# A change to a kernel

A Trainium2 kernel in raw Bass. Each change is traced through the code before it is run; then its result is given, and at the end why.

## The inputs

The reference program's inputs, by name, type and shape:

~~~text
x: float32 [32, 128, 128]
ctx_1024: float32 [32, 128, 128]
L0_xattn_Wq: float32 [128, 128]
L0_xattn_bq: float32 [128]
L0_xattn_Wk: float32 [128, 128]
L0_xattn_bk: float32 [128]
L0_xattn_Wv: float32 [128, 128]
L0_xattn_bv: float32 [128]
L0_xattn_Wo: float32 [128, 128]
L0_xattn_bo: float32 [128]
L0_ffn_conf_w: float32 [8, 128]
L0_ffn_conf_b: float32 [8]
L0_ffn_gate_w: float32 [8, 512, 128]
L0_ffn_up_w: float32 [8, 512, 128]
L0_ffn_down_w: float32 [8, 128, 512]
L0_ffn_wealth: float32 [8]
~~~

## The kernel

This version passes the check below. Parts that the changes do not touch are left out, as marked.

~~~python
from contextlib import ExitStack
import concourse.bass as bass
from concourse import mybir
ALU = mybir.AluOpType
ACT = mybir.ActivationFunctionType
# ... lines 6 to 12 stand in the diff
def attention_moe_kernel(nc, x, ctx_in, Wq, bq, Wk, bk, Wv, bv, Wo, bo,
                         conf_w, conf_b, gate_w, up_w, down_w, wealth, out):
    NB, L, D = x.shape
    E, I, _ = gate_w.shape
    H, HD = 16, D // 16
    UB = 4
    UNITS = NB // UB
    UT = UB * L
    CH = 64
    NCH = UB * L // CH
# ... lines 23 to 28 stand in the diff
            return ctx.enter_context(nc.sbuf_tensor(name, shape, dt))
        def sem(name):
            return ctx.enter_context(nc.semaphore(name))
        ident = sb("ident", [P, P])
# ... lines 33 to 36 left out
        ones = sb("ones", [P, P])
# ... lines 38 to 40 left out
        iota8 = sb("iota8", [P, E])
# ... lines 42 to 44 left out
        bq_one, bk_one = sb("bq_one", [P, 1]), sb("bk_one", [P, 1])
# ... lines 46 to 49 left out
        x_all = sb("x_all", [P, NB, P])
# ... lines 51 to 68 left out
        rZ = [sb(f"rZ{i}", [P, UT]) for i in range(2)]
        Pm = sb("Pm", [P, 4, UT])
        oT = sb("oT", [P, UT])
        stats2 = sb("stats2", [P, UB, 6])
# ... lines 73 to 82 stand in the diff
        top = sb("top", [P, UB, 8])
# ... lines 84 to 99 stand in the diff
        const_dve = sem("const_dve")
# ... lines 101 to 134 left out
        stats2_done = sem("stats2_done")
        mv2_done = sem("mv2_done")
        ve2_done = sem("ve2_done")
        rstd2_done = sem("rstd2_done")
# ... lines 139 to 146 stand in the diff
        router = sem("router")
# ... lines 148 to 170 stand in the diff
                run(i * 2 + 1, 1)
                run(i * 2 + 2, 0)
            run(UNITS - 1, (UNITS - 1) % 2)
        class Units:
            def __init__(self, engine, body):
# ... lines 176 to 181 stand in the diff
            return isinstance(u, int) and u == UNITS - 1
        @block.sync
        def _(sp):
            def load_unit(u, par):
                if not (isinstance(u, int) and u < 2):
                    sp.wait_ge(x_loaded[par], 16 * ((u - par) // 2) if isinstance(u, int) else 16 * (u // 2))
# ... lines 188 to 204 left out
            for dst, src in ((bq_c, bq), (bk_c, bk)):
                sp.dma_start(dst[:], src.unsqueeze(1)).then_inc(const_loaded, 16)
# ... lines 207 to 209 left out
            with sp.Fori(0, (UNITS - 2) // 2) as i:
# ... lines 211 to 221 stand in the diff
            def made(ins):
                ins.then_inc(const_made, 1)
                n_made[0] += 1
                pool.wait_ge(const_made, n_made[0])
# ... lines 226 to 234 left out
            ones_h = ones[:, 0:H].rearrange("p (r j) -> p r j", r=RG)
            made(pool.affine_select(headsel[:], ones_h, [[-4 * HD, RG], [-HD, 4]], ALU.is_ge, 0.0, base=0, channel_multiplier=1))
            made(pool.affine_select(headsel[:], headsel[:], [[4 * HD, RG], [HD, 4]], ALU.is_ge, 0.0, base=HD - 1, channel_multiplier=-1))
            bd = blockdiag[:].rearrange("p (h k) -> p h k", h=H)
# ... lines 239 to 245 stand in the diff
                pool.wait_ge(ve_done, u + 1)
                pool.tensor_tensor(rs[:], ve[:], minus_half[:], ALU.pow).then_inc(rs_done, 1)
            def front(u):
                rstd(mv1_done, mv1, ve1, ve1_done, rstd1, rstd1_done, u)
# ... lines 250 to 269 stand in the diff
                act.wait_ge(w_ps, 3 * u + m + 1)
                act.activation(w_hi[:, bass.ds(u * (3 * I) + m * I, I)], bank[2 + m % 2][:], ACT.Copy, scale=WSCALE).then_inc(whi_done, 1)
            def front_copies(u, par):
                act.wait_ge(xT_ps, u + 1)
                act.activation(xT[:], bank[0][:], ACT.Copy).then_inc(xT_copied, 1)
# ... lines 275 to 279 left out
            def front_exp(u, par):
                for m, (ps, ready, bneg) in enumerate(((bank[0], q_ps, bq_neg), (bank[1], k_ps, bk_neg))):
                    act.wait_ge(ready, u + 1)
                    act.activation(neg[:, m, :], ps[:], ACT.Relu, bias=bneg[:], scale=-1.0).then_inc(neg_done, 1)
                    act.wait_ge(neg_done, 2 * u + m + 1)
                    act.activation(expn[:, m, :], neg[:, m, :], ACT.Exp, scale=-1.0).then_inc(exp_done, 1)
# ... lines 286 to 326 stand in the diff
                for b in range(UB):
                    dve.bn_stats(st[:, b, :], x_all[:, bass.ds(u * UB + b, 1), :].rearrange("p o d -> p (o d)")).then_inc(st_done, 1)
            def aggregate(mv, st, mv_done):
                for b in range(UB):
                    dve.bn_aggr(mv[:, b, :], st[:, b, :]).then_inc(mv_done, 1)
# ... lines 332 to 335 left out
            def wait_x1(u):
                dve.wait_ge(x1_done, u + 1)
            def wait_stats2(u):
                dve.wait_ge(stats2_done, UB * (u + 1))
# ... lines 340 to 380 left out
            def front_state(u, par):
                dve.wait_ge(state_ps, u + 1)
                dve.tensor_tensor(state[par][:], bank[1][:].rearrange("p (b k) -> p b k", b=UB),
                                  blockdiag[:].unsqueeze(1).to_broadcast([P, UB, P]), ALU.mult).then_inc(state_done, 1)
            def mask_scores(u, t):
                dve.wait_ge(scores_ps, NBLK * u + t + 1)
                if t >= 4:
                    dve.wait_ge(av_done, NBLK * u + t - 3)
                dve.tensor_tensor(Pm[:, t % 4, :].rearrange("p (n t) -> p n t", t=CH),
                                  bank[4 + t % 2][:].rearrange("p (n t) -> p n t", t=CH),
                                  causal[:].unsqueeze(1).to_broadcast([P, UT // CH, CH]), ALU.mult).then_inc(p_done, 1)
            def tail_o(u, par):
                dve.wait_ge(av_done, NBLK * (u + 1))
                dve.wait_ge(rz_done, u + 1)
                dve.tensor_tensor(oT[:], bank[6][:], rZ[par][:], ALU.mult).then_inc(o_done, 1)
            def tail_x1(u):
                dve.wait_ge(ao_ps, u + 1)
# ... lines 398 to 421 stand in the diff
                done(dve.tensor_tensor(bids[:], conf_e[:], wealth_b[:].unsqueeze(1).to_broadcast([P, UB, E]), ALU.mult))
                dve.memset(carrier[:], 0.0)
                for b in range(UB):
                    dve.max(top[:, b, :], bids[:, b, :]).then_inc(top_done, 1)
# ... lines 426 to 501 stand in the diff
                dve.tensor_scalar(b_n[:], b_c[:], -1.0, None, ALU.mult).then_inc(const_dve, 1)
                dve.tensor_scalar(b_1[:], b_c[:], 1.0, None, ALU.add).then_inc(const_dve, 1)
            dve.tensor_reduce(headmask[:], headsel[:].rearrange("p r j -> p j r"), AX_X, ALU.add).then_inc(const_dve, 1)
            dve.wait_ge(confT_ps, 1)
            dve.tensor_copy(confT[:], bank[7][:, 0:E]).then_inc(const_dve, 1)
# ... lines 507 to 510 left out
            aggregate(mv1, stats1, mv1_done)
            front_norm(0, 0)
            front_qk(0, 0)
# ... lines 514 to 519 stand in the diff
            wait_x1(UNITS - 1)
# ... lines 521 to 542 stand in the diff
                if m == 0:
                    pe.wait_ge(w_loaded[par], 48 * (u // 2) + 48)
                    if not first(u):
# ... lines 546 to 548 left out
                for c in range(IC):
                    ins = pe.transpose(bank[2 + m % 2][:, c * P:(c + 1) * P], w_raw[par][:, m, c * P:(c + 1) * P], ident[:])
                ins.then_inc(w_ps, 1)
            def front_transposes(u, par):
# ... lines 553 to 555 left out
                for b in range(UB):
                    ins = pe.transpose(bank[0][:, b * L:(b + 1) * L], xhat[:, b, :], ident[:])
# ... lines 558 to 561 left out
                for b in range(UB):
                    ins = pe.transpose(bank[1][:, b * L:(b + 1) * L], ctx_s[par][:, b, :], ident[:])
                ins.then_inc(cT_ps, 1)
            def front_project(u, par):
# ... lines 566 to 573 left out
                for c in range(NCH):
                    ins = pe.matmul(bank[2 + c // 4][:, (c % 4) * P:(c % 4 + 1) * P], cT[:, c, :, :], Wv_s[:], start=True, stop=True)
                ins.then_inc(v_ps, 1)
            def front_ktok(u, par):
                pe.wait_ge(qk_done, 2 * u + 2)
                for b in range(UB):
                    ins = pe.transpose(bank[0][:, b * P:(b + 1) * P], kT[:, b * L:(b + 1) * L], ident[:])
                ins.then_inc(ktok_ps, 1)
            def front_state(u, par):
                pe.wait_ge(ktok_copied, u + 1)
                pe.wait_ge(vexp_done, 10 * (u + 1))
                for b in range(UB):
                    ins = pe.matmul(bank[1][:, b * P:(b + 1) * P], Ktok[:, b, :], Vtok[:, b, :], start=True, stop=True)
                ins.then_inc(state_ps, 1)
            def scores(u, par, t):
# ... lines 589 to 596 left out
                for n in range(4):
                    c = bb * 4 + n
                    for j in range(2):
                        ins = pe.matmul(bank[4 + t % 2][:, (n * 2 + j) * CH:(n * 2 + j + 1) * CH],
# ... lines 601 to 603 left out
            def values(u, par, t):
# ... lines 605 to 614 left out
                for n in range(4):
                    c = bb * 4 + n
                    for j in range(2):
                        ins = pe.matmul(bank[6][rows, c * CH:(c + 1) * CH], Vexp[par][:, c, r, j, :],
                                        Pm[:, t % 4, (n * 2 + j) * CH:(n * 2 + j + 1) * CH],
                                        start=False, stop=(j == 1), skip_group_check=True)
                ins.then_inc(av_done, 1)
# ... lines 622 to 676 stand in the diff
            front_transposes(0, 0)
# ... lines 678 to 724 stand in the diff
def kernel(**inputs):
# ... lines 726 to 740 left out
~~~

## The check

Each version is built for the chip and then run in the instruction-level simulator with its race detector on. The run must end, and the outputs must be finite and agree with the reference within bounds. A version can fail by a data race, a semaphore race, a deadlock, NaN or inf, wrong values, a read of memory that it has not written, or a refusal by the build. The simulator fills memory that was never written with NaN and refuses most reads of bytes that still belong to an earlier tile.

## Change 1, to the kernel above

~~~diff
--- before.py
+++ after.py
@@ -6,7 +6,9 @@
 AX_X = mybir.AxisListType.X
 F32 = mybir.dt.float32
 F16 = mybir.dt.float16
+BF16 = mybir.dt.bfloat16
 U32 = mybir.dt.uint32
+I32 = mybir.dt.int32
 P = 128
 WSCALE = 64.0
 EPS = 1e-5
@@ -23,6 +25,12 @@
     RG = 4
     NBLK = 2 * RG
     IC = I // P
+    TOP = 2
+    NT = NB * L
+    REGION = NT + P
+    ROW = D + 2
+    TILES = NT * TOP // P + E
+    FAR = 4.0 * NT
     assert L == P and D == P and E == UNITS and HD == 8 and L == 2 * CH
     with ExitStack() as ctx:
         def sb(name, shape, dt=F32):
@@ -73,10 +81,8 @@
         mv2 = sb("mv2", [P, UB, 2])
         ve2 = sb("ve2", [P, UB])
         rstd2 = sb("rstd2", [P, UB])
-        x2hat = sb("x2hat", [P, UB, P])
+        x2hat = [sb(f"x2hat{i}", [P, UB, P]) for i in range(2)]
         x2T = sb("x2T", [P, UT])
-        x2hi = sb("x2hi", [P, NB * L], F16)
-        x2lo = sb("x2lo", [P, NB * L], F16)
         conf = sb("conf", [P, UB, E])
         conf_e = sb("conf_e", [P, UB, E])
         bids = sb("bids", [P, UB, E])
@@ -84,16 +90,57 @@
         topi = sb("topi", [P, UB, 8], U32)
         vdiff = sb("vdiff", [P, UB])
         vexp = sb("vexp", [P, UB])
-        wts = sb("wts", [P, 2, UB])
-        hot = sb("hot", [P, 2, UB, E])
-        comb = sb("comb", [P, NB, E])
+        wts = sb("wts", [P, UB])
+        hot = sb("hot", [P, TOP, UB, E])
+        chosen = sb("chosen", [P, UB, E], BF16)
+        chosen_sum = sb("chosen_sum", [P, E])
+        before = sb("before", [P, E], BF16)
+        earlier = sb("earlier", [P, P], BF16)
+        ones_b = sb("ones_b", [P, P], BF16)
+        region = sb("region", [P, E])
+        rank = sb("rank", [P, UB, E])
+        place = sb("place", [P, TOP, UB, E])
+        rows_to = sb("rows_to", [P, TOP, UB], U32)
+        pair_id = sb("pair_id", [P, UB, TOP])
+        unit_ids = sb("unit_ids", [P, UB, TOP])
+        unit_start = sb("unit_start", [P, UB, TOP])
+        token_rows = sb("token_rows", [P, UB, TOP, ROW])
+        row_halves = token_rows[:].rearrange("p b s r -> p (b s r)").bitcast(F16).rearrange("p (b s r) -> p b s r", b=UB, s=TOP)
+        pad_row = sb("pad_row", [P, ROW])
+        ident_h = sb("ident_h", [P, P], F16)
+        tile_no = sb("tile_no", [1, TILES])
+        count = sb("count", [1, E])
+        pad_at = sb("pad_at", [1, E], I32)
+        blocks_u = sb("blocks_u", [1, E], U32)
+        blocks_s = sb("blocks_s", [1, E], U32)
+        blocks = sb("blocks", [1, E])
+        blocks_to = sb("blocks_to", [1, E])
+        passed = sb("passed", [1, TILES, E])
+        passed_blocks = sb("passed_blocks", [1, TILES, E])
+        tile_expert = sb("tile_expert", [1, TILES])
+        tile_start = sb("tile_start", [1, TILES])
+        tile_row = sb("tile_row", [1, TILES])
+        row_at = sb("row_at", [1, TILES], I32)
+        col_at = sb("col_at", [1, TILES], I32)
         w_raw = [sb(f"w_raw{i}", [P, 3, IC * P]) for i in range(2)]
         w_hi = sb("w_hi", [P, E * 3 * IC * P], F16)
         w_lo = sb("w_lo", [P, E * 3 * IC * P], F16)
+        xg = sb("xg", [P, 4, ROW])
+        xg_halves = xg[:].rearrange("p k r -> p (k r)").bitcast(F16).rearrange("p (k r) -> p k r", k=4)
+        xgT = sb("xgT", [P, 2, 2 * P], F16)
+        y_to = sb("y_to", [P, 4], U32)
+        y_scale = sb("y_scale", [P, 4])
         silu = sb("silu", [P, 2, UT])
+        silu_warm = sb("silu_warm", [P, 1])
         hid = sb("hid", [P, 2, UT])
         hid_hi = sb("hid_hi", [P, 2, UT], F16)
         hid_lo = sb("hid_lo", [P, 2, UT], F16)
+        y_sb = sb("y_sb", [P, 4, P])
+        BACK = UNITS // 2 * UB * TOP * P
+        y_back = [w[:, 0:2 * BACK].bitcast(F32).rearrange("p (u b s d) -> p u b s d", u=UNITS // 2, b=UB, s=TOP)
+                  for w in (w_hi, w_lo)]
+        by_expert = nc.dram_tensor("by_expert", (E * REGION + P, ROW), F32, kind="Internal").ap()
+        by_token = nc.dram_tensor("by_token", (NT * TOP, D), F32, kind="Internal").ap()
         bank = [ctx.enter_context(nc.psum_tensor(f"bank{i}", [P, 512], F32)) for i in range(8)]
         const_loaded = sem("const_loaded")
         const_made = sem("const_made")
@@ -139,8 +186,10 @@
         x2hat_done = sem("x2hat_done")
         x2T_ps = sem("x2T_ps")
         x2T_copied = sem("x2T_copied")
-        x2hi_done = sem("x2hi_done")
-        x2lo_done = sem("x2lo_done")
+        row_hi_done = sem("row_hi_done")
+        row_lo_done = sem("row_lo_done")
+        row_id_done = sem("row_id_done")
+        id_next = sem("id_next")
         lg_ps = sem("lg_ps")
         lg_done = sem("lg_done")
         lg_exp = sem("lg_exp")
@@ -148,23 +197,43 @@
         top_done = sem("top_done")
         vdiff_done = sem("vdiff_done")
         vexp_act = sem("vexp_act")
+        weights_done = sem("weights_done")
+        rank_ps = sem("rank_ps")
+        placing = sem("placing")
+        before_done = sem("before_done")
+        rows_to_done = sem("rows_to_done")
+        dispatched = sem("dispatched")
+        padded = sem("padded")
+        count_ps = sem("count_ps")
+        pad_at_done = sem("pad_at_done")
+        table = sem("table")
         w_ps = sem("w_ps")
         whi_done = sem("whi_done")
         wlo_done = sem("wlo_done")
-        gu_ps = sem("gu_ps")
+        xg_loaded = [sem(f"xg_loaded{i}") for i in range(4)]
+        xgT_ps = sem("xgT_ps")
+        xgT_copied = sem("xgT_copied")
+        y_to_done = sem("y_to_done")
+        gate_ps = sem("gate_ps")
+        up_ps = sem("up_ps")
         silu_done = sem("silu_done")
         hid_done = sem("hid_done")
         hi_done = sem("hi_done")
         lo_done = sem("lo_done")
-        hid_used = sem("hid_used")
         y_ps = sem("y_ps")
-        acc_done = sem("acc_done")
+        y_done = sem("y_done")
+        y_stored = [sem(f"y_stored{i}") for i in range(4)]
+        y_loaded = [sem(f"y_loaded{i}") for i in range(UNITS)]
+        sum_done = sem("sum_done")
+        out_done = sem("out_done")
         stored = sem("stored")
         block = ctx.enter_context(nc.Block())
         x_tok = x.rearrange("b t d -> t b d")
         ctx_tok = ctx_in.rearrange("b t d -> t b d")
         out_tok = out.rearrange("b t d -> t b d")
-        N_MADE = 13
+        N_LOADS = 11
+        TABLE = 15
+        N_MADE = 24
         def steady(run):
             run(0, 0)
             with run.engine.Fori(0, (UNITS - 2) // 2) as i:
@@ -176,6 +245,18 @@
                 self.engine, self.body = engine, body
             def __call__(self, u, par):
                 self.body(u, par)
+        def tiles(engine, step, ahead=0):
+            for i in range(4):
+                step(i, i)
+            with engine.Fori(0, TILES // 4 - 2) as n:
+                for k in range(4):
+                    step(n * 4 + (4 + k), k)
+            for i in range(TILES - 4, TILES + ahead):
+                step(i, i % 4)
+        def at_least(i, n):
+            return not isinstance(i, int) or i >= n
+        def before_end(i, n=TILES):
+            return not isinstance(i, int) or i < n
         def first(u):
             return isinstance(u, int) and u == 0
         def last(u):
@@ -211,11 +292,31 @@
                 for par in range(2):
                     load_unit(i * 2 + 2 + par, par)
                     load_w(i * 2 + 2 + par, par)
-            with sp.Fori(0, UNITS) as g:
-                sp.wait_ge(acc_done, (E - 1) * UNITS * UB + UB * (g + 1))
-                sp.dma_start(out_tok[:, bass.ds(g * UB, UB), :], x_all[:, bass.ds(g * UB, UB), :]).then_inc(stored, 16)
+            sp.wait_ge(const_made, N_MADE)
+            sp.dma_start(by_expert[E * REGION:E * REGION + P, :], pad_row[:]).then_inc(padded, 16)
+            sp.wait_ge(pad_at_done, 1)
+            for e in range(E):
+                at = sp.value_load(pad_at[0:1, e:e + 1], min_val=e * REGION, max_val=e * REGION + NT)
+                sp.dma_start(by_expert[bass.ds(at, P), :], pad_row[:]).then_inc(padded, 16)
+            sp.wait_ge(padded, 16 * (E + 1))
+            sp.wait_ge(table, TABLE)
+            def load_tile(i, k):
+                at = sp.value_load(row_at[0:1, bass.ds(i, 1)], min_val=0, max_val=E * REGION)
+                if at_least(i, 4):
+                    sp.wait_ge(y_to_done, 2 * (i - 3))
+                    sp.wait_ge(xgT_ps, i - 3)
+                sp.wait_ge(dispatched, 16 * NB * TOP)
+                sp.dma_start(xg[:, k, :], by_expert[bass.ds(at, P), :]).then_inc(xg_loaded[k], 16)
+            tiles(sp, load_tile)
+            for k in range(4):
+                sp.wait_ge(y_stored[k], 16 * (TILES // 4))
+            back = by_token.rearrange("(u b t s) d -> u t b s d", u=UNITS, b=UB, s=TOP)
+            for u in range(UNITS):
+                sp.dma_start(y_back[u % 2][:, u // 2], back[u]).then_inc(y_loaded[u], 16)
+            for u in range(UNITS):
+                sp.wait_ge(out_done, u + 1)
+                sp.dma_start(out_tok[:, bass.ds(u * UB, UB), :], x_all[:, bass.ds(u * UB, UB), :]).then_inc(stored, 16)
             sp.wait_ge(stored, 16 * UNITS)
-        N_LOADS = 11
         @block.gpsimd
         def _(pool):
             n_made = [0]
@@ -239,7 +340,19 @@
             made(pool.affine_select(bd, ones[:].rearrange("p (h k) -> p h k", h=H), [[-HD, H], [0, HD]], ALU.is_ge, 0.0, base=0, channel_multiplier=1))
             made(pool.affine_select(bd, bd, [[HD, H], [0, HD]], ALU.is_ge, 0.0, base=HD - 1, channel_multiplier=-1))
             made(pool.iota(iota8[:], [[1, E]], base=0, channel_multiplier=0, allow_small_or_imprecise_dtypes=True))
+            made(pool.tensor_copy(ident_h[:], ident[:]))
+            made(pool.memset(ones_b[:], 1.0))
+            made(pool.affine_select(earlier[:], ones_b[:], [[1, P]], ALU.is_gt, 0.0, base=0, channel_multiplier=-1))
+            made(pool.iota(region[:], [[REGION, E]], base=0, channel_multiplier=0, allow_small_or_imprecise_dtypes=True))
+            made(pool.iota(pair_id[:], [[TOP * L, UB], [1, TOP]], base=0, channel_multiplier=TOP, allow_small_or_imprecise_dtypes=True))
+            made(pool.iota(tile_no[:], [[1, TILES]], base=0, channel_multiplier=0, allow_small_or_imprecise_dtypes=True))
+            made(pool.memset(before[:], 0.0))
+            made(pool.memset(unit_ids[:], float(TOP * UT)))
+            made(pool.memset(unit_start[:], 0.0))
+            made(pool.memset(pad_row[:], 0.0))
+            made(pool.memset(pad_row[:, D + 1:D + 2], FAR))
             pool.wait_ge(const_loaded, 16 * N_LOADS)
+            pool.wait_ge(const_made, N_MADE)
             def rstd(mv_done, mv, ve, ve_done, rs, rs_done, u):
                 pool.wait_ge(mv_done, UB * (u + 1))
                 pool.tensor_tensor(ve[:], mv[:, :, 1], eps[:], ALU.add).then_inc(ve_done, 1)
@@ -250,20 +363,48 @@
                 pool.wait_ge(xhat_done, UB * (u + 1))
                 xu = x_all[:, bass.ds(u * UB, UB), :]
                 pool.tensor_tensor(xu, xu, bo_b[:].unsqueeze(1).to_broadcast([P, UB, P]), ALU.add).then_inc(xb_done, 1)
-            def tail(u):
+            def tail(u, par):
                 rstd(mv2_done, mv2, ve2, ve2_done, rstd2, rstd2_done, u)
+                pool.wait_ge(row_hi_done, u + 1)
+                for s in range(TOP):
+                    pool.tensor_tensor(row_halves[:, :, s, D:2 * D], x2hat[par][:], row_halves[:, :, s, 0:D], ALU.subtract).then_inc(row_lo_done, 1)
+                if not first(u):
+                    pool.wait_ge(id_next, u)
+                pool.tensor_tensor(token_rows[:, :, :, D + 1], pair_id[:], unit_start[:], ALU.add).then_inc(row_id_done, 1)
+            def dispatch(u):
+                pool.wait_ge(row_lo_done, TOP * (u + 1))
+                pool.wait_ge(weights_done, TOP * (u + 1))
+                pool.wait_ge(rows_to_done, u + 1)
+                pool.wait_ge(row_id_done, u + 1)
+                pool.tensor_tensor(unit_start[:], unit_start[:], unit_ids[:], ALU.add).then_inc(id_next, 1)
+                for b in range(UB):
+                    for s in range(TOP):
+                        pool.indirect_dma_start(by_expert, bass.IndirectOffsetOnAxis(ap=rows_to[:, s, b:b + 1], axis=0),
+                                                token_rows[:, b, s, :], None).then_inc(dispatched, 16)
             def body(u, par):
                 if not last(u):
                     front(u + 1)
                 if not first(u):
-                    tail(u - 1)
+                    tail(u - 1, 1 - par)
+                    dispatch(u - 1)
             front(0)
             steady(Units(pool, body))
-            tail(UNITS - 1)
-            with pool.Fori(0, E * UNITS) as n:
-                for c in range(IC):
-                    pool.wait_ge(hi_done, IC * n + c + 1)
-                    pool.tensor_tensor(hid_lo[:, c % 2, :], hid[:, c % 2, :], hid_hi[:, c % 2, :], ALU.subtract).then_inc(lo_done, 1)
+            tail(UNITS - 1, (UNITS - 1) % 2)
+            dispatch(UNITS - 1)
+            def tile_step(i, k):
+                if at_least(i, 2):
+                    pool.wait_ge(y_done, i - 1)
+                if before_end(i):
+                    pool.wait_ge(xg_loaded[k], 16 * (i // 4) + 16)
+                    if at_least(i, 4):
+                        pool.wait_ge(y_stored[k], 16 * (i // 4))
+                    pool.tensor_tensor(y_scale[:, k:k + 1], xg[:, k, D:D + 1], ones[:, 0:1], ALU.mult).then_inc(y_to_done, 1)
+                    pool.tensor_copy(y_to[:, k:k + 1], xg[:, k, D + 1:D + 2]).then_inc(y_to_done, 1)
+                if at_least(i, 2):
+                    kk = (k - 2) % 4
+                    pool.indirect_dma_start(by_token, bass.IndirectOffsetOnAxis(ap=y_to[:, kk:kk + 1], axis=0),
+                                            y_sb[:, kk, :], None, bounds_check=NT * TOP - 1, oob_is_err=False).then_inc(y_stored[kk], 16)
+            tiles(pool, tile_step, 2)
         @block.scalar
         def _(act):
             def weights(u, m):
@@ -286,41 +427,60 @@
             def front_ktok(u, par):
                 act.wait_ge(ktok_ps, u + 1)
                 act.activation(Ktok[:].rearrange("p b d -> p (b d)"), bank[0][0:CH, :], ACT.Copy).then_inc(ktok_copied, 1)
-            def tail_x2(u):
+            def tail_x2(u, par):
                 act.wait_ge(x2T_ps, u + 1)
                 act.activation(x2T[:], bank[7][:], ACT.Copy).then_inc(x2T_copied, 1)
-                act.activation(x2hi[:, bass.ds(u * UT, UT)], bank[7][:], ACT.Copy).then_inc(x2hi_done, 1)
-            def tail_router(u):
+                if not first(u):
+                    act.wait_ge(dispatched, 16 * UB * TOP * u)
+                act.activation(row_halves[:, :, :, 0:D], x2hat[par][:].unsqueeze(2).to_broadcast([P, UB, TOP, D]), ACT.Copy).then_inc(row_hi_done, 1)
+            def tail_exp1(u):
                 act.wait_ge(lg_done, u + 1)
                 act.activation(conf_e[:], conf[:], ACT.Exp, scale=-1.0).then_inc(lg_exp, 1)
+            def tail_exp2(u):
                 act.wait_ge(vdiff_done, u + 1)
                 act.activation(vexp[:], vdiff[:], ACT.Exp).then_inc(vexp_act, 1)
             def body(u, par):
                 weights(u, 0)
                 weights(u, 1)
+                if not last(u):
+                    front_copies(u + 1, 1 - par)
                 weights(u, 2)
-                if not last(u):
-                    front_copies(u + 1, 1 - par)
+                if not first(u):
+                    tail_x2(u - 1, 1 - par)
+                if not last(u):
                     front_exp(u + 1, 1 - par)
                 if not first(u):
-                    tail_x2(u - 1)
+                    tail_exp1(u - 1)
                 if not last(u):
                     front_ktok(u + 1, 1 - par)
                 if not first(u):
-                    tail_router(u - 1)
+                    tail_exp2(u - 1)
             act.wait_ge(const_dve, 6)
             front_copies(0, 0)
             front_exp(0, 0)
             front_ktok(0, 0)
             steady(Units(act, body))
-            tail_x2(UNITS - 1)
-            tail_router(UNITS - 1)
-            with act.Fori(0, E * UNITS) as n:
-                for c in range(IC):
-                    act.wait_ge(gu_ps, IC * n + c + 1)
-                    act.activation(silu[:, c % 2, :], bank[c % 2][:], ACT.Silu, scale=1.0 / WSCALE).then_inc(silu_done, 1)
-                    act.wait_ge(hid_done, IC * n + c + 1)
-                    act.activation(hid_hi[:, c % 2, :], hid[:, c % 2, :], ACT.Copy).then_inc(hi_done, 1)
+            tail_x2(UNITS - 1, (UNITS - 1) % 2)
+            tail_exp1(UNITS - 1)
+            tail_exp2(UNITS - 1)
+            def tile_step(i, k):
+                if before_end(i):
+                    act.wait_ge(gate_ps, i + 1)
+                    if at_least(i, 2):
+                        act.wait_ge(hid_done, i - 1)
+                    act.activation(silu[:, k % 2, :], bank[k % 2][:], ACT.Silu, scale=1.0 / WSCALE).then_inc(silu_done, 1)
+                if at_least(i, 2):
+                    kk = (k - 2) % 4
+                    act.wait_ge(y_ps, i - 1)
+                    act.wait_ge(y_to_done, 2 * (i - 1))
+                    if at_least(i, 6):
+                        act.wait_ge(y_stored[kk], 16 * ((i - 2) // 4))
+                    act.activation(y_sb[:, kk, :], bank[6 + k % 2][:, 0:P], ACT.Copy, scale=y_scale[:, kk:kk + 1]).then_inc(y_done, 1)
+                if before_end(i):
+                    act.wait_ge(hid_done, i + 1)
+                    act.activation(hid_hi[:, k % 2, :], hid[:, k % 2, :], ACT.Copy).then_inc(hi_done, 1)
+            act.activation(silu_warm[:], bq_one[:], ACT.Silu)
+            tiles(act, tile_step, 2)
         @block.vector
         def _(dve):
             def stats(u, st, st_done):
@@ -398,24 +558,23 @@
                 dve.wait_ge(xb_done, u + 1)
                 xu = x_all[:, bass.ds(u * UB, UB), :]
                 dve.tensor_tensor(xu, bank[7][:].rearrange("p (b d) -> p b d", b=UB), xu, ALU.add).then_inc(x1_done, 1)
-            def tail_norm(u):
+            def tail_norm(u, par):
                 dve.wait_ge(rstd2_done, u + 1)
                 for b in range(UB):
-                    dve.tensor_scalar(x2hat[:, b, :], x_all[:, bass.ds(u * UB + b, 1), :].rearrange("p o d -> p (o d)"),
+                    dve.tensor_scalar(x2hat[par][:, b, :], x_all[:, bass.ds(u * UB + b, 1), :].rearrange("p o d -> p (o d)"),
                                       mv2[:, b, 0:1], rstd2[:, b:b + 1], ALU.subtract, ALU.mult).then_inc(x2hat_done, 1)
-            def tail_lo(u):
-                dve.wait_ge(x2hi_done, u + 1)
-                dve.tensor_tensor(x2lo[:, bass.ds(u * UT, UT)], bank[7][:], x2hi[:, bass.ds(u * UT, UT)], ALU.subtract).then_inc(x2lo_done, 1)
-            ROUTER = 15
-            def tail_router(u):
-                step = [ROUTER * u]
-                def done(ins):
-                    ins.then_inc(router, 1)
-                    step[0] = step[0] + 1
-                    dve.wait_ge(router, step[0])
+            ROUTER = 12
+            def tail_bids(u):
                 dve.wait_ge(lg_ps, u + 1)
                 lg = bank[7][:, 0:UB * E].rearrange("p (b e) -> p b e", b=UB)
                 dve.tensor_tensor(conf[:], lg, cb_b[:].unsqueeze(1).to_broadcast([P, UB, E]), ALU.add).then_inc(lg_done, 1)
+            def tail_choose(u):
+                step = [ROUTER * u]
+                def done(ins, wait=True):
+                    ins.then_inc(router, 1)
+                    step[0] = step[0] + 1
+                    if wait:
+                        dve.wait_ge(router, step[0])
                 dve.wait_ge(lg_exp, u + 1)
                 done(dve.tensor_scalar(conf[:], conf_e[:], 1.0, None, ALU.add))
                 done(dve.reciprocal(conf_e[:], conf[:]))
@@ -426,76 +585,82 @@
                 dve.wait_ge(top_done, UB * (u + 1))
                 dve.tensor_tensor(vdiff[:], top[:, :, 1], top[:, :, 0], ALU.subtract).then_inc(vdiff_done, 1)
                 for b in range(UB):
-                    ins = dve.max_index(topi[:, b, :], top[:, b, :], bids[:, b, :])
-                    if b < UB - 1:
-                        ins.then_inc(router, 1)
-                        step[0] = step[0] + 1
-                done(ins)
-                for s in range(2):
-                    ins = dve.tensor_tensor(hot[:, s], iota8[:].unsqueeze(1).to_broadcast([P, UB, E]),
-                                            topi[:, :, s:s + 1].to_broadcast([P, UB, E]), ALU.is_equal)
-                    ins.then_inc(router, 1)
-                    step[0] = step[0] + 1
+                    done(dve.max_index(topi[:, b, :], top[:, b, :], bids[:, b, :]), wait=(b == UB - 1))
+                for s in range(TOP):
+                    done(dve.tensor_tensor(hot[:, s], iota8[:].unsqueeze(1).to_broadcast([P, UB, E]),
+                                           topi[:, :, s:s + 1].to_broadcast([P, UB, E]), ALU.is_equal), wait=(s == 1))
+                done(dve.tensor_tensor(chosen[:], hot[:, 0], hot[:, 1], ALU.add))
                 dve.wait_ge(vexp_act, u + 1)
                 done(dve.tensor_scalar(vdiff[:], vexp[:], 1.0, None, ALU.add))
-                done(dve.reciprocal(wts[:, 0, :], vdiff[:]))
-                done(dve.tensor_tensor(wts[:, 1, :], wts[:, 0, :], vexp[:], ALU.mult))
-                for s in range(2):
-                    done(dve.scalar_tensor_tensor(hot[:, s], hot[:, s], 1.0 / WSCALE,
-                                                  wts[:, s, :].unsqueeze(2).to_broadcast([P, UB, E]), ALU.mult, ALU.mult))
-                dve.tensor_tensor(comb[:, bass.ds(u * UB, UB), :], hot[:, 0], hot[:, 1], ALU.add).then_inc(router, 1)
-                assert isinstance(u, int) is False or step[0] + 1 == ROUTER * (u + 1), step[0] + 1 - ROUTER * u
+                done(dve.reciprocal(wts[:], vdiff[:]))
+                if not first(u):
+                    dve.wait_ge(dispatched, 16 * UB * TOP * u)
+                dve.tensor_scalar(token_rows[:, :, 0, D], wts[:], 1.0 / WSCALE, None, ALU.mult).then_inc(weights_done, 1)
+                dve.scalar_tensor_tensor(token_rows[:, :, 1, D], wts[:], 1.0 / WSCALE, vexp[:], ALU.mult, ALU.mult).then_inc(weights_done, 1)
+            def tail_place(u):
+                dve.wait_ge(rank_ps, u + 1)
+                dve.tensor_tensor(rank[:], bank[7][:, 64:64 + UB * E].rearrange("p (b e) -> p b e", b=UB),
+                                  region[:].unsqueeze(1).to_broadcast([P, UB, E]), ALU.add).then_inc(placing, 1)
+                dve.tensor_reduce(chosen_sum[:], chosen[:].rearrange("p b e -> p e b"), AX_X, ALU.add).then_inc(placing, 1)
+                dve.wait_ge(placing, 3 * u + 2)
+                dve.tensor_tensor(place[:], hot[:], rank[:].unsqueeze(1).to_broadcast([P, TOP, UB, E]), ALU.mult).then_inc(placing, 1)
+                dve.tensor_tensor(before[:], before[:], chosen_sum[:], ALU.add).then_inc(before_done, 1)
+                dve.wait_ge(placing, 3 * u + 3)
+                with nc.allow_low_precision(reason="a row's number is a whole number, exact in any of the types"):
+                    dve.tensor_reduce(rows_to[:], place[:], AX_X, ALU.add).then_inc(rows_to_done, 1)
             def weights(u, m):
                 dve.wait_ge(whi_done, 3 * u + m + 1)
                 cols = bass.ds(u * (3 * I) + m * I, I)
                 dve.scalar_tensor_tensor(w_lo[:, cols], bank[2 + m % 2][:], WSCALE, w_hi[:, cols], ALU.mult, ALU.subtract).then_inc(wlo_done, 1)
             def body(u, par):
+                if not first(u):
+                    tail_o(u - 1, 1 - par)
                 if not last(u):
                     wait_x(u + 1, 1 - par)
-                if not first(u):
-                    tail_o(u - 1, 1 - par)
-                mask_scores(u, 0)
+                mask_scores(u, 1)
                 if not last(u):
                     front_stats(u + 1, 1 - par)
+                if not first(u):
+                    tail_x1(u - 1)
                 weights(u, 0)
                 if not last(u):
                     wait_stats1(u + 1)
-                mask_scores(u, 1)
+                if not first(u):
+                    wait_x1(u - 1)
+                mask_scores(u, 2)
                 if not last(u):
                     aggregate(mv1, stats1, mv1_done)
+                if not first(u):
+                    stats(u - 1, stats2, stats2_done)
                 weights(u, 1)
                 if not last(u):
                     front_norm(u + 1, 1 - par)
-                mask_scores(u, 2)
-                if not first(u):
-                    tail_x1(u - 1)
-                    wait_x1(u - 1)
+                if not first(u):
+                    wait_stats2(u - 1)
                 mask_scores(u, 3)
                 if not first(u):
-                    stats(u - 1, stats2, stats2_done)
+                    aggregate(mv2, stats2, mv2_done)
+                mask_scores(u, 4)
+                if not first(u):
+                    tail_norm(u - 1, 1 - par)
                 weights(u, 2)
-                if not first(u):
-                    wait_stats2(u - 1)
-                mask_scores(u, 4)
-                if not first(u):
-                    aggregate(mv2, stats2, mv2_done)
+                mask_scores(u, 5)
                 if not last(u):
                     front_qk(u + 1, 1 - par)
-                if not first(u):
-                    tail_norm(u - 1)
-                mask_scores(u, 5)
+                mask_scores(u, 6)
                 if not last(u):
                     front_v(u + 1, 1 - par)
-                mask_scores(u, 6)
-                if not first(u):
-                    tail_lo(u - 1)
-                if not last(u):
+                if not first(u):
+                    tail_bids(u - 1)
+                mask_scores(u, 7)
+                if not first(u):
+                    tail_choose(u - 1)
+                if not last(u):
+                    front_state(u + 1, 1 - par)
                     front_z(u + 1, 1 - par)
-                mask_scores(u, 7)
-                if not last(u):
-                    front_state(u + 1, 1 - par)
-                if not first(u):
-                    tail_router(u - 1)
+                    mask_scores(u + 1, 0)
+                if not first(u):
+                    tail_place(u - 1)
             dve.wait_ge(const_loaded, 16 * N_LOADS)
             dve.wait_ge(const_made, N_MADE)
             for b_c, b_n, b_1 in ((bq_c, bq_neg, bq_one), (bk_c, bk_neg, bk_one)):
@@ -514,6 +679,7 @@
             front_v(0, 0)
             front_z(0, 0)
             front_state(0, 0)
+            mask_scores(0, 0)
             steady(Units(dve, body))
             tail_o(UNITS - 1, (UNITS - 1) % 2)
             tail_x1(UNITS - 1)
@@ -521,22 +687,57 @@
             stats(UNITS - 1, stats2, stats2_done)
             wait_stats2(UNITS - 1)
             aggregate(mv2, stats2, mv2_done)
-            tail_norm(UNITS - 1)
-            tail_lo(UNITS - 1)
-            tail_router(UNITS - 1)
-            with dve.Fori(0, E) as e:
-                with dve.Fori(0, UNITS) as g:
-                    n = e * UNITS + g
-                    for c in range(IC):
-                        dve.wait_ge(silu_done, IC * n + c + 1)
-                        dve.scalar_tensor_tensor(hid[:, c % 2, :], bank[2 + c % 2][:], 1.0 / WSCALE, silu[:, c % 2, :],
-                                                 ALU.mult, ALU.mult).then_inc(hid_done, 1)
-                    dve.wait_ge(y_ps, n + 1)
-                    for b in range(UB):
-                        t = g * UB + b
-                        xt = x_all[:, bass.ds(t, 1), :].rearrange("p o d -> p (o d)")
-                        w = comb[:].rearrange("p t e -> p (t e)")[:, bass.ds(t * E + e, 1)]
-                        dve.scalar_tensor_tensor(xt, bank[4][:, b * P:(b + 1) * P], w, xt, ALU.mult, ALU.add).then_inc(acc_done, 1)
+            tail_norm(UNITS - 1, (UNITS - 1) % 2)
+            tail_bids(UNITS - 1)
+            tail_choose(UNITS - 1)
+            tail_place(UNITS - 1)
+            n_table = [0]
+            def entry(ins):
+                ins.then_inc(table, 1)
+                n_table[0] += 1
+                dve.wait_ge(table, n_table[0])
+            dve.wait_ge(count_ps, 1)
+            entry(dve.tensor_copy(count[:], bank[7][0:1, 96:96 + E]))
+            dve.tensor_tensor(pad_at[:], count[:], region[0:1, :], ALU.add).then_inc(pad_at_done, 1)
+            entry(dve.tensor_scalar(blocks_u[:], count[:], float(P - 1), None, ALU.add))
+            entry(dve.tensor_scalar(blocks_s[:], blocks_u[:], P.bit_length() - 1, None, ALU.logical_shift_right))
+            entry(dve.tensor_copy(blocks[:], blocks_s[:]))
+            entry(dve.tensor_tensor_scan(blocks_to[:], ones[0:1, 0:E], blocks[:], 0.0, ALU.mult, ALU.add))
+            entry(dve.tensor_tensor(passed[:], tile_no[:].unsqueeze(2).to_broadcast([1, TILES, E]),
+                                    blocks_to[:].unsqueeze(1).to_broadcast([1, TILES, E]), ALU.is_ge))
+            entry(dve.tensor_reduce(tile_expert[:], passed[:], AX_X, ALU.add))
+            entry(dve.tensor_tensor(passed_blocks[:], passed[:], blocks[:].unsqueeze(1).to_broadcast([1, TILES, E]), ALU.mult))
+            entry(dve.tensor_reduce(tile_start[:], passed_blocks[:], AX_X, ALU.add))
+            entry(dve.tensor_tensor(tile_start[:], tile_no[:], tile_start[:], ALU.subtract))
+            entry(dve.tensor_scalar(tile_start[:], tile_start[:], float(P), None, ALU.mult))
+            entry(dve.scalar_tensor_tensor(tile_row[:], tile_expert[:], float(REGION), tile_start[:], ALU.mult, ALU.add))
+            entry(dve.tensor_scalar(row_at[:], tile_row[:], float(E * REGION), None, ALU.min))
+            entry(dve.tensor_scalar(tile_row[:], tile_expert[:], float(E - 1), None, ALU.min))
+            entry(dve.tensor_scalar(col_at[:], tile_row[:], float(3 * I), None, ALU.mult))
+            assert n_table[0] == TABLE, n_table[0]
+            def copy_T(i, k):
+                dve.wait_ge(xgT_ps, i + 1)
+                if at_least(i, 2):
+                    dve.wait_ge(up_ps, i - 1)
+                dve.tensor_copy(xgT[:, k % 2, :], bank[4 + k % 2][:, 0:P].bitcast(F16)).then_inc(xgT_copied, 1)
+            def tile_step(i, k):
+                dve.wait_ge(silu_done, i + 1)
+                dve.wait_ge(up_ps, i + 1)
+                dve.scalar_tensor_tensor(hid[:, k % 2, :], bank[2 + k % 2][:], 1.0 / WSCALE, silu[:, k % 2, :],
+                                         ALU.mult, ALU.mult).then_inc(hid_done, 1)
+                if before_end(i, TILES - 2):
+                    copy_T(i + 2, k + 2)
+                dve.wait_ge(hi_done, i + 1)
+                dve.tensor_tensor(hid_lo[:, k % 2, :], hid[:, k % 2, :], hid_hi[:, k % 2, :], ALU.subtract).then_inc(lo_done, 1)
+            copy_T(0, 0)
+            copy_T(1, 1)
+            tiles(dve, tile_step)
+            for u in range(UNITS):
+                dve.wait_ge(y_loaded[u], 16)
+                xu = x_all[:, u * UB:(u + 1) * UB, :]
+                dve.tensor_tensor(xu, xu, y_back[u % 2][:, u // 2, :, 0, :], ALU.add).then_inc(sum_done, 1)
+                dve.wait_ge(sum_done, u + 1)
+                dve.tensor_tensor(xu, xu, y_back[u % 2][:, u // 2, :, 1, :], ALU.add).then_inc(out_done, 1)
         @block.tensor
         def _(pe):
             def weights(u, par, m):
@@ -622,55 +823,67 @@
             def tail_out(u):
                 pe.wait_ge(o_done, u + 1)
                 if not first(u):
-                    pe.wait_ge(lg_done, u)
+                    pe.wait_ge(rows_to_done, u)
                 for b in range(UB):
                     ins = pe.matmul(bank[7][:, b * P:(b + 1) * P], oT[:, b * L:(b + 1) * L], Wo_s[:], start=True, stop=True)
                 ins.then_inc(ao_ps, 1)
-            def tail_x2(u):
+            def tail_x2(u, par):
                 pe.wait_ge(x2hat_done, UB * (u + 1))
                 for b in range(UB):
-                    ins = pe.transpose(bank[7][:, b * L:(b + 1) * L], x2hat[:, b, :], ident[:])
+                    ins = pe.transpose(bank[7][:, b * L:(b + 1) * L], x2hat[par][:, b, :], ident[:])
                 ins.then_inc(x2T_ps, 1)
             def tail_logits(u):
                 pe.wait_ge(x2T_copied, u + 1)
-                pe.wait_ge(x2lo_done, u + 1)
                 for b in range(UB):
                     ins = pe.matmul(bank[7][:, b * E:(b + 1) * E], x2T[:, b * L:(b + 1) * L], confT[:], start=True, stop=True)
                 ins.then_inc(lg_ps, 1)
+            def tail_rank(u):
+                pe.wait_ge(router, 12 * u + 10)
+                if not first(u):
+                    pe.wait_ge(before_done, u)
+                ps = bank[7][:, 64:64 + UB * E]
+                pe.matmul(ps, earlier[:], chosen[:].rearrange("p b e -> p (b e)"), start=True, stop=False, skip_group_check=True)
+                for b in range(UB - 1):
+                    pe.matmul(ps[:, (b + 1) * E:].rearrange("p (n e) -> p n e", e=E), ones_b[:],
+                              chosen[:, b:b + 1, :].to_broadcast([P, UB - 1 - b, E]), start=False, stop=False, skip_group_check=True)
+                pe.matmul(ps.rearrange("p (b e) -> p b e", b=UB), ones_b[:], before[:].unsqueeze(1).to_broadcast([P, UB, E]),
+                          start=False, stop=True, skip_group_check=True).then_inc(rank_ps, 1)
             def body(u, par):
-                scores(u, par, 0)
+                if not first(u):
+                    tail_out(u - 1)
                 weights(u, par, 0)
-                scores(u, par, 1)
-                if not first(u):
-                    tail_out(u - 1)
-                weights(u, par, 1)
                 values(u, par, 0)
                 scores(u, par, 2)
+                weights(u, par, 1)
                 values(u, par, 1)
                 scores(u, par, 3)
                 if not last(u):
                     front_transposes(u + 1, 1 - par)
-                weights(u, par, 2)
                 values(u, par, 2)
                 scores(u, par, 4)
-                if not last(u):
-                    front_project(u + 1, 1 - par)
+                weights(u, par, 2)
                 values(u, par, 3)
                 scores(u, par, 5)
+                if not first(u):
+                    tail_x2(u - 1, 1 - par)
+                if not last(u):
+                    front_project(u + 1, 1 - par)
                 values(u, par, 4)
                 scores(u, par, 6)
                 if not first(u):
-                    tail_x2(u - 1)
-                if not last(u):
-                    front_ktok(u + 1, 1 - par)
+                    tail_logits(u - 1)
                 values(u, par, 5)
                 scores(u, par, 7)
+                if not last(u):
+                    front_ktok(u + 1, 1 - par)
                 values(u, par, 6)
+                values(u, par, 7)
                 if not last(u):
                     front_state(u + 1, 1 - par)
-                if not first(u):
-                    tail_logits(u - 1)
-                values(u, par, 7)
+                    scores(u + 1, 1 - par, 0)
+                    scores(u + 1, 1 - par, 1)
+                if not first(u):
+                    tail_rank(u - 1)
             pe.wait_ge(const_made, N_MADE)
             pe.wait_ge(const_loaded, 16 * N_LOADS)
             pe.transpose(bank[7][:, 0:E], conf_s[:], ident[0:E, 0:E]).then_inc(confT_ps, 1)
@@ -678,47 +891,62 @@
             front_project(0, 0)
             front_ktok(0, 0)
             front_state(0, 0)
+            scores(0, 0, 0)
+            scores(0, 0, 1)
             steady(Units(pe, body))
             tail_out(UNITS - 1)
-            tail_x2(UNITS - 1)
+            tail_x2(UNITS - 1, (UNITS - 1) % 2)
             tail_logits(UNITS - 1)
+            tail_rank(UNITS - 1)
+            pe.wait_ge(before_done, UNITS)
+            pe.matmul(bank[7][:, 96:96 + E], ones_b[:], before[:], start=True, stop=True).then_inc(count_ps, 1)
+            def transposes(i, k):
+                pe.wait_ge(xg_loaded[k % 4], 16 * (i // 4) + 16)
+                if at_least(i, 2):
+                    pe.wait_ge(xgT_copied, i - 1)
+                for half in range(2):
+                    ins = pe.transpose(bank[4 + k % 2][:, half * (P // 2):(half + 1) * (P // 2)].bitcast(F16),
+                                       xg_halves[:, k % 4, half * P:(half + 1) * P], ident_h[:])
+                ins.then_inc(xgT_ps, 1)
+            def gate_up(i, k):
+                col = pe.value_load(col_at[0:1, bass.ds(i, 1)], min_val=0, max_val=(E - 1) * 3 * I)
+                pe.wait_ge(xgT_copied, i + 1)
+                if at_least(i, 2):
+                    pe.wait_ge(hid_done, i - 1)
+                x_hi, x_lo = xgT[:, k % 2, 0:P], xgT[:, k % 2, P:2 * P]
+                for m, ready in ((0, gate_ps), (1, up_ps)):
+                    for c in range(IC):
+                        ps = bank[2 * m + k % 2][:, c * P:(c + 1) * P]
+                        w = bass.ds(col + (m * I + c * P), P)
+                        pe.matmul(ps, w_hi[:, w], x_hi, start=(c == 0), stop=False, skip_group_check=True)
+                        pe.matmul(ps, w_hi[:, w], x_lo, start=False, stop=False, skip_group_check=True)
+                        ins = pe.matmul(ps, w_lo[:, w], x_hi, start=False, stop=True, skip_group_check=True)
+                    ins.then_inc(ready, 1)
+            def down(i, k):
+                col = pe.value_load(col_at[0:1, bass.ds(i, 1)], min_val=0, max_val=(E - 1) * 3 * I)
+                pe.wait_ge(lo_done, i + 1)
+                if at_least(i, 2):
+                    pe.wait_ge(y_done, i - 1)
+                ps = bank[6 + k % 2][:, 0:P]
+                for c in range(IC):
+                    h = slice(c * P, (c + 1) * P)
+                    w = bass.ds(col + (2 * I + c * P), P)
+                    pe.matmul(ps, hid_hi[:, k % 2, h], w_hi[:, w], start=(c == 0), stop=False)
+                    pe.matmul(ps, hid_hi[:, k % 2, h], w_lo[:, w], start=False, stop=False)
+                    ins = pe.matmul(ps, hid_lo[:, k % 2, h], w_hi[:, w], start=False, stop=(c == IC - 1))
+                ins.then_inc(y_ps, 1)
+            def tile_step(i, k):
+                if before_end(i):
+                    gate_up(i, k)
+                if before_end(i, TILES - 2):
+                    transposes(i + 2, k + 2)
+                if at_least(i, 2):
+                    down(i - 2, (k - 2) % 4)
             pe.wait_ge(wlo_done, 3 * E)
-            pe.wait_ge(router, 15 * UNITS)
-            with pe.Fori(0, E) as e:
-                with pe.Fori(0, UNITS) as g:
-                    n = e * UNITS + g
-                    def gate_up(c):
-                        if c >= 2:
-                            pe.wait_ge(hid_done, IC * n + c - 1)
-                        for m in range(2):
-                            ps = bank[2 * m + c % 2]
-                            col = e * (3 * I) + (m * I + c * P)
-                            tok = bass.ds(g * UT, UT)
-                            pe.matmul(ps[:], w_hi[:, bass.ds(col, P)], x2hi[:, tok], start=True, stop=False)
-                            pe.matmul(ps[:], w_hi[:, bass.ds(col, P)], x2lo[:, tok], start=False, stop=False)
-                            ins = pe.matmul(ps[:], w_lo[:, bass.ds(col, P)], x2hi[:, tok], start=False, stop=True)
-                        ins.then_inc(gu_ps, 1)
-                    def down(c):
-                        pe.wait_ge(lo_done, IC * n + c + 1)
-                        col = e * (3 * I) + (2 * I + c * P)
-                        for b in range(UB):
-                            ps = bank[4][:, b * P:(b + 1) * P]
-                            tok = slice(b * P, (b + 1) * P)
-                            pe.matmul(ps, hid_hi[:, c % 2, tok], w_hi[:, bass.ds(col, P)], start=(c == 0 and b == 0), stop=False, skip_group_check=True)
-                            pe.matmul(ps, hid_hi[:, c % 2, tok], w_lo[:, bass.ds(col, P)], start=False, stop=False, skip_group_check=True)
-                            ins = pe.matmul(ps, hid_lo[:, c % 2, tok], w_hi[:, bass.ds(col, P)], start=False, stop=(c == IC - 1), skip_group_check=True)
-                        if c == IC - 1:
-                            ins.then_inc(y_ps, 1)
-                        else:
-                            ins.then_inc(hid_used, 1)
-                    gate_up(0)
-                    gate_up(1)
-                    down(0)
-                    gate_up(2)
-                    down(1)
-                    gate_up(3)
-                    down(2)
-                    down(3)
+            pe.wait_ge(table, TABLE)
+            transposes(0, 0)
+            transposes(1, 1)
+            tiles(pe, tile_step, 2)
 _INS = ['x', 'ctx_1024', 'L0_xattn_Wq', 'L0_xattn_bq', 'L0_xattn_Wk', 'L0_xattn_bk', 'L0_xattn_Wv', 'L0_xattn_bv',
         'L0_xattn_Wo', 'L0_xattn_bo', 'L0_ffn_conf_w', 'L0_ffn_conf_b', 'L0_ffn_gate_w', 'L0_ffn_up_w',
         'L0_ffn_down_w', 'L0_ffn_wealth']
~~~

### Trace

Step 1. Hunks in order.
- Constants: adds TOP, NT, REGION, ROW, TILES, FAR and two dtypes.
- Buffers: x2hat doubled, x2hi/x2lo/comb removed; routing tables, token_rows, xg, xgT, y_sb, DRAM by_expert and by_token, and y_back aliasing w_hi/w_lo added.
- Semaphores: gu_ps, hid_used, acc_done, x2hi/x2lo removed; gate_ps, up_ps, rank_ps, dispatched, padded, table and per-slot ones added. N_MADE becomes 24.
- `tiles` helper. SP: pads, tile loads, reload, output.
- Pool: constants, row halves, scatter by expert, scatter by token.
- ACT: row halves, split exponentials, tile step. DVE: router, placing, tile table, tile step, reordered body.
- PE: rank matmuls on bank 7, reordered body, tile step on banks 0-7.

Step 2. Sizes. E = UNITS = 8 and UB = 4 give NB = 32, NT = 4096, REGION = 4224, TILES = 72, ROW = 130. `hid` [P, 2, 512] holds IC = 4 chunks of 128. A row is 256 halves (hi, lo), then words 128 (weight) and 129 (id). y_back needs 8192 of w_hi's 12288 columns. Removing x2hi/x2lo frees 16 KiB per partition and comb 1 KiB; the additions are near 20 KiB, so growth is small.

Step 3. Counts. Pool gains eleven `made` calls: 13 + 11 = 24. `entry` is called 15 times, equal to TABLE. Router: two, bids, four max_index, two hot, chosen (10), vdiff, reciprocal (12). PE's `12 * u + 10` is therefore chosen. Dispatch totals 8·4·2·16 = 1024 = `16 * NB * TOP`.

Step 4. Does `mask_scores(u + 1, 0)` overwrite Pm slot 0 before values(u, 4) reads it? With t = 0 there is no av_done wait, and tail_o(u) now comes later. DVE's preceding `front_state` waits `state_ps`, and PE issues that after `values(u, par, 7)`. Matmuls complete in program order, as the Trainium skill states, so slot 0 is free. For bank 4, scores(u+1, 0) follows values(u, 7), the same predecessor as before. Bank 6 is guarded by PE's tail_out first waiting `o_done`. The bodies of front_z and front_v are left out; whether front_z could move past front_state cannot be read there.

Step 5. Does the new body cycle? In body(u), PE tail_out(u-1) needs tail_o, DVE's first work, and rows_to_done u-1, from the body before. PE tail_x2(u-1) needs tail_norm, which precedes DVE mask 5. ACT copies x2T before front_exp, so tail_logits proceeds; tail_bids feeds tail_exp1; front_ktok waits only qk_done, and tail_exp2 then releases tail_choose. PE's tail_rank follows, then tail_place. ACT's dispatched wait concerns units through u-2, issued in Pool's previous body. No cycle appears in printed lines.

Step 6. Bank 7. tail_x2 writes after x2hat_done, which follows DVE's read for x1. Logits wait x2T_copied; rank waits router, after lg was read. The rank chain starts once on columns 64:96, clearing the bits while leaving data, and later matmuls add to those columns. Next, tail_out waits rows_to_done, after the rank read. The count matmul waits before_done 8, after the last rank read. Nothing collides.

Step 7. Is `before` ordered? DVE writes it after rank_ps(u), hence after PE read it, and after `placing` 3u+2. PE waits before_done u, and DVE's next read follows rank_ps from that matmul. Its values are at most 32 per partition, exact in bf16. Row numbers up to 33920 are exact in fp32.

Step 8. token_rows: ACT's hi write, DVE's weight write and, through row_hi_done, Pool's lo and id writes all follow the full dispatched count of the prior unit. No later unit's DMA can be in flight to fill that count, since dispatch waits row_lo_done of its own unit. rows_to is rewritten after the same wait in tail_choose. x2hat[par] is rewritten two units later after rstd2_done, which Pool issues after its dispatch waited row_lo_done. pair_id = 256b + 2t + s plus 1024u matches `(u b t s)`. unit_start is advanced after row_id_done and read after id_next.

Step 9. Table. blocks = (count + 127) >> 7; the scan accumulates; passed counts finished experts; row = expert·4224 + 128·(tile − start). Spare tiles get expert 8 and clamp to 33792, the pad block. Partial tiles read pads written at count..count+127. SP waits padded 144 and dispatched 1024, so every loaded row was written. Pad ids are 16384, over the bound 8191, and are dropped with `oob_is_err=False`. Each real pair writes its by_token row, so the reload sees no unwritten row. Dispatch and pad writes are unordered, but their rows are disjoint.

Step 10. Tile pipeline, first trips. PE transposes 0, 1 into banks 4, 5; gate_up(0) waits xgT_copied 1; transposes(2) waits the same. DVE step 0 makes hid, copies tile 2 after up_ps 1, then hid_lo after hi_done 1. At PE step 2, gate_up waits hid_done 1 (banks 0, 2 and silu consumed), transposes(4) waits xgT_copied 3, and down(0) waits lo_done 1. SP's tile 4 waits y_to_done 2 and xgT_ps 1. All producers came earlier.

Step 11. Could DVE step 2 overwrite hid_lo[0] while down(0) reads it? DVE has no y_ps wait. It waits hi_done 3, and ACT's step 2 waits y_ps 1 before producing hid_hi. That orders both hid_hi and hid_lo. Likewise Pool's scatter reads y_to after y_done, which followed ACT's `y_to_done` wait.

Step 12. Middle and end. At i = 6 ACT waits y_stored[0] 16, from Pool step 2. At symbolic i = 4, `(i - 2) // 4` = 0 is harmless. At i = 73 tile 71 is copied into slot 3 after y_stored[3] ≥ 16·17; each slot ends at 16·18, SP's wait. That chain reaches y_done, y_ps and the last weight reads, so y_back's aliasing is ordered. Each reload has its own semaphore, and sum_done separates DVE's two adds.

Step 13. Legality. The fp16 transposes write fp16 pairs of unit step into 64-word halves, and DVE reads exactly those 256 halves. GpSimd has no PSUM operand. The U32 reduction stands in allow_low_precision. Whether value_load has enough registers is not shown.

Step 14. No fault was found in printed lines. The riskiest access is DVE's overwrite of hid_lo, closed by `act.wait_ge(y_ps, i - 1)` ahead of hi_done; next comes Pm slot 0, closed by state_ps. Residual risk lies in hidden front_z and in how the detector treats scattered rows. The forecast is a pass.

Verdict before the run: it passes the check (chance of passing: 72 in 100).

### Result

The version passed the check.

## Why change 1 passed

A near version produced NaN or inf:

~~~text
NonfiniteError: row_buf has 7 nan elements, 0.021033653846153848%
~~~

From that version to this one (the hunks that bear on the fault; 8 others are left out):

~~~diff
--- before.py
+++ after.py
@@ -29,5 +29,5 @@
     NT = NB * L
     REGION = NT + P
-    ROW = 2 * D + 4
+    ROW = D + 2
     TILES = NT * TOP // P + E
     FAR = 4.0 * NT
@@ -105,6 +105,7 @@
         unit_ids = sb("unit_ids", [P, UB, TOP])
         unit_start = sb("unit_start", [P, UB, TOP])
-        row_buf = sb("row_buf", [P, UB, TOP, ROW], F16)
-        pad_row = sb("pad_row", [P, ROW], F16)
+        token_rows = sb("token_rows", [P, UB, TOP, ROW])
+        row_halves = token_rows[:].rearrange("p b s r -> p (b s r)").bitcast(F16).rearrange("p (b s r) -> p b s r", b=UB, s=TOP)
+        pad_row = sb("pad_row", [P, ROW])
         ident_h = sb("ident_h", [P, P], F16)
         tile_no = sb("tile_no", [1, TILES])
@@ -138,5 +140,5 @@
         y_back = [w[:, 0:2 * BACK].bitcast(F32).rearrange("p (u b s d) -> p u b s d", u=UNITS // 2, b=UB, s=TOP)
                   for w in (w_hi, w_lo)]
-        by_expert = nc.dram_tensor("by_expert", (E * REGION + P, ROW), F16, kind="Internal").ap()
+        by_expert = nc.dram_tensor("by_expert", (E * REGION + P, ROW), F32, kind="Internal").ap()
         by_token = nc.dram_tensor("by_token", (NT * TOP, D), F32, kind="Internal").ap()
         bank = [ctx.enter_context(nc.psum_tensor(f"bank{i}", [P, 512], F32)) for i in range(8)]
@@ -363,13 +364,12 @@
                 xu = x_all[:, bass.ds(u * UB, UB), :]
                 pool.tensor_tensor(xu, xu, bo_b[:].unsqueeze(1).to_broadcast([P, UB, P]), ALU.add).then_inc(xb_done, 1)
-            row_f = row_buf[:].rearrange("p b s r -> p (b s r)").bitcast(F32).rearrange("p (b s r) -> p b s r", b=UB, s=TOP)
             def tail(u, par):
                 rstd(mv2_done, mv2, ve2, ve2_done, rstd2, rstd2_done, u)
                 pool.wait_ge(row_hi_done, u + 1)
                 for s in range(TOP):
-                    pool.tensor_tensor(row_buf[:, :, s, D:2 * D], x2hat[par][:], row_buf[:, :, s, 0:D], ALU.subtract).then_inc(row_lo_done, 1)
+                    pool.tensor_tensor(row_halves[:, :, s, D:2 * D], x2hat[par][:], row_halves[:, :, s, 0:D], ALU.subtract).then_inc(row_lo_done, 1)
                 if not first(u):
                     pool.wait_ge(id_next, u)
-                pool.tensor_tensor(row_f[:, :, :, D + 1], pair_id[:], unit_start[:], ALU.add).then_inc(row_id_done, 1)
+                pool.tensor_tensor(token_rows[:, :, :, D + 1], pair_id[:], unit_start[:], ALU.add).then_inc(row_id_done, 1)
             def dispatch(u):
                 pool.wait_ge(row_lo_done, TOP * (u + 1))
@@ -381,5 +381,5 @@
                     for s in range(TOP):
                         pool.indirect_dma_start(by_expert, bass.IndirectOffsetOnAxis(ap=rows_to[:, s, b:b + 1], axis=0),
-                                                row_buf[:, b, s, :], None).then_inc(dispatched, 16)
+                                                token_rows[:, b, s, :], None).then_inc(dispatched, 16)
             def body(u, par):
                 if not last(u):
@@ -434,5 +433,5 @@
                 if not first(u):
                     act.wait_ge(dispatched, 16 * UB * TOP * u)
-                act.activation(row_buf[:, :, :, 0:D], x2hat[par][:].unsqueeze(2).to_broadcast([P, UB, TOP, D]), ACT.Copy).then_inc(row_hi_done, 1)
+                act.activation(row_halves[:, :, :, 0:D], x2hat[par][:].unsqueeze(2).to_broadcast([P, UB, TOP, D]), ACT.Copy).then_inc(row_hi_done, 1)
             def tail_exp1(u):
                 act.wait_ge(lg_done, u + 1)
@@ -597,6 +596,6 @@
                 if not first(u):
                     dve.wait_ge(dispatched, 16 * UB * TOP * u)
-                dve.tensor_scalar(row_f[:, :, 0, D], wts[:], 1.0 / WSCALE, None, ALU.mult).then_inc(weights_done, 1)
-                dve.scalar_tensor_tensor(row_f[:, :, 1, D], wts[:], 1.0 / WSCALE, vexp[:], ALU.mult, ALU.mult).then_inc(weights_done, 1)
+                dve.tensor_scalar(token_rows[:, :, 0, D], wts[:], 1.0 / WSCALE, None, ALU.mult).then_inc(weights_done, 1)
+                dve.scalar_tensor_tensor(token_rows[:, :, 1, D], wts[:], 1.0 / WSCALE, vexp[:], ALU.mult, ALU.mult).then_inc(weights_done, 1)
             def tail_place(u):
                 dve.wait_ge(rank_ps, u + 1)
~~~

The place most easily broken is the mixed row: fp16 hi and lo halves beside an fp32 weight and id, moved by one DMA. `token_rows = sb("token_rows", [P, UB, TOP, ROW])` keeps it right by typing the row F32, with the halves reached through `row_halves`.

The near version typed it F16, `row_buf = sb("row_buf", [P, UB, TOP, ROW], F16)`, with ROW = 260. The message's share fits one [128, 260] source: 7 / 33280 = 0.0210337%, so the access is likely the scatter of `row_buf[:, b, s, :]`. The low half of an fp32 weight is arbitrary bits; read as fp16 it is NaN when its exponent field is all ones and its mantissa is not zero. Ids cannot do this: a whole number up to 8191 leaves bit 10 of its low half zero. An unwritten word would have held the NaN fill in all 128 partitions, not in 7 elements.

Under F32 the reverse reading is safe. An fp32 NaN needs bits 14 to 7 of the upper half all ones, which as fp16 is already inf or NaN, and x2hat's halves are finite. The rule, that a DMA's source is checked for NaN in the dtype in which it is read (here also the tile's declared dtype), is inferred from the message's element count. A same-dtype copy is no cast, so the chip would likely move those bytes intact; not run.

The trace in hindsight. Step 14's pass rests on steps 3 to 12, whose counts and waits hold on recounting: 13 + 11 = 24 constants, 15 table entries, 12 router steps, dispatched 1024, 18 stores per slot.

The trace missed the risk that the near version shows. Step 13 checks the legality of the fp16 transposes, but no step asks whether two packed fp16 halves can read as an fp32 NaN, or an fp32 word as an fp16 one. Step 14 therefore names `hid_lo` as the riskiest access; that overwrite is indeed closed by `act.wait_ge(y_ps, i - 1)`.

The pass settles for the build the register doubt in step 13, and for the simulator the detector doubt in step 14. Step 4 left the hidden front_z body open.

To carry over. When one buffer packs fp16 data beside fp32 words, check what every word becomes in the dtype of the view through which each DMA reads it: F32 is safe over finite fp16 pairs, while F16 over arbitrary fp32 bits can read as NaN to the checker.
